# A change to a kernel

A Trainium2 kernel in raw Bass for eight cores. Each change is traced through the code before it is run; then its result is given, and at the end why.

## The inputs

From the reference program:

~~~python
kernel_name = 'mk_sandwich_d1_jaxref_2048_ff61f4'
~~~

The reference program's inputs, by name, type and shape, before any split over the cores:

~~~text
L0_attn_hidden_states: float32 [2, 4096, 2048]
L0_attn_wq: float32 [2048, 2048]
L0_attn_bq: float32 [2048]
L0_attn_wk: float32 [2048, 2048]
L0_attn_bk: float32 [2048]
L0_attn_wv: float32 [2048, 2048]
L0_attn_bv: float32 [2048]
L0_attn_wo: float32 [2048, 2048]
L0_attn_bo: float32 [2048]
L0_ffn_W1: float32 [8192, 2048]
L0_ffn_W2: float32 [2048, 8192]
L0_ffn_W3: float32 [8192, 2048]
~~~

## The kernel

This version passes the check below. Parts that the changes do not touch are left out, as marked.

~~~python
import numpy as np
import ml_dtypes
import contextlib
import concourse.bass as bass
import concourse.mybir as mybir
from concourse.bass_utils import run_bass_kernel_spmd
F32 = mybir.dt.float32
BF16 = mybir.dt.bfloat16
AF = mybir.ActivationFunctionType
ALU = mybir.AluOpType
bfloat16 = ml_dtypes.bfloat16
N_CORES = 8
D = 2048
HF = 8192
NH = 16
DH = 128
SB = 4096
SP = 1024
TAU = SB // 128
EXP_SHIFT = -12.0
EXP_SCALE = float(1.0 / np.sqrt(DH))
EPS = 1e-5
KB = 1024
CHUNKS = ([(n, kind, i) for n in range(3) for kind in "kv" for i in range(4) if (n, kind, i) != (0, "v", 0)]
          + [(3, "v", i) for i in range(4)] + [(3, "qk", 0)])
NC = len(CHUNKS)
DUOS = [(c, i) for c, (n, kind, x) in enumerate(CHUNKS) for i in range(2 if kind == "v" else 1)]
ND = len(DUOS)
FIRST = [min(d for d in range(ND) if DUOS[d][0] == c) for c in range(NC)]
LAST = [max(d for d in range(ND) if DUOS[d][0] == c) for c in range(NC)]
POS = [min(c for c in range(NC) if CHUNKS[c][0] == n) for n in range(4)]
GROUP = [1, 2, 3, 0]
PM, CP, EV = 14, 8, 6
NB = 14
NF = 32
FM = 14
def pair_blocks(w, half):
    n = w.shape[0] // (2 * half)
    t = w.T.reshape(2, 8, 128, n, 2, half).transpose(3, 2, 4, 0, 1, 5)
    return np.ascontiguousarray(t.reshape(n, 128, 32 * half))
# ... lines 41 to 56 left out
def build_program():
    nc = bass.Bass("TRN2", target_bir_lowering=False)
    x_all = nc.dram_tensor("x_all", [SB, D], F32, kind="ExternalInput").ap()
    wqb = nc.dram_tensor("wqb", [8, 128, 4096], F32, kind="ExternalInput").ap()
    wkb = nc.dram_tensor("wkb", [8, 128, 4096], F32, kind="ExternalInput").ap()
    wvb = nc.dram_tensor("wvb", [4, 128, 8192], F32, kind="ExternalInput").ap()
    wob = nc.dram_tensor("wob", [4, 128, 8192], F32, kind="ExternalInput").ap()
    w13 = nc.dram_tensor("w13", [NF, 128, 8192], F32, kind="ExternalInput").ap()
    w2b = nc.dram_tensor("w2b", [16, 128, 8192], F32, kind="ExternalInput").ap()
    bcols = nc.dram_tensor("bcols", [128, 48], F32, kind="ExternalInput").ap()
    brow = nc.dram_tensor("brow", [1, D], F32, kind="ExternalInput").ap()
    consts = nc.dram_tensor("consts", [128, 256], BF16, kind="ExternalInput").ap()
    out = nc.dram_tensor("out", [SP, D], F32, kind="ExternalOutput").ap()
    wk_bf = nc.dram_tensor("wk_bf", [8, 128, 4096], BF16).ap()
    wv_bf = nc.dram_tensor("wv_bf", [4, 128, 8192], BF16).ap()
    wo_bf = nc.dram_tensor("wo_bf", [4, 128, 8192], BF16).ap()
    kd = nc.dram_tensor("kd", [NH, 128, 3072], BF16).ap()
    vd = nc.dram_tensor("vd", [NH, 128, SB], BF16).ap()
    rsd = nc.dram_tensor("rsd", [NH, SP], F32).ap()
    yd = nc.dram_tensor("yd", [SP, D], F32).ap()
    hd = nc.dram_tensor("hd", [64, 128, SP], BF16).ap()
    od = nc.dram_tensor("od", [SP, D], F32).ap()
    sb_const = nc.alloc_sbuf_tensor("sb_const", [128, 8], F32)
# ... lines 80 to 82 left out
    sb_ident = nc.alloc_sbuf_tensor("sb_ident", [128, 128], BF16)
    sb_h128 = nc.alloc_sbuf_tensor("sb_h128", [128, 128], BF16)
    sb_bcol = nc.alloc_sbuf_tensor("sb_bcol", [128, 48], F32)
    sb_ones = nc.alloc_sbuf_tensor("sb_ones", [128, 2], BF16)
    sb_st = nc.alloc_sbuf_tensor("sb_st", [128, 64], F32)
    sb_rc = nc.alloc_sbuf_tensor("sb_rc", [128, 16], F32)
    sb_sh = nc.alloc_sbuf_tensor("sb_sh", [128, 8], F32)
    BASE = 17664
    def at(name, cols, dtype, off):
        return nc.alloc_sbuf_tensor_at(name, [128, cols], dtype, offset=BASE + int(off * KB))
    XB = [at(f"XB{i}", 16 * SP, BF16, 32 * i) for i in range(2)]
    T = at("T", 3 * 4096, BF16, 64)
# ... lines 95 to 100 left out
    attnT = at("attnT", NH * SP, BF16, 0)
# ... lines 102 to 106 left out
    QT = [at(f"QT{i}", SP, BF16, 164 + 2 * i) for i in range(4)]
    K0 = [at(f"K0{i}", SP, BF16, (172, 174, 112, 114)[i]) for i in range(4)]
    VB = [at(f"VB{i}", SB, BF16, 176 + 8 * i) for i in range(2)]
    P = [at(f"P{i}", SP, BF16, 104 + 2 * i) for i in range(4)]
    R = [at(f"R{i}", SP, BF16, 136 + 2 * i) for i in range(7)]
    rinvb = at("rinvb", SP, F32, 198)
    Oun = [at("Oun0", SP, F32, 116), at("Oun1", SP, F32, 202)]
    Wo = at("Wo", 4 * 8192, BF16, 32)
    bo = at("bo", D, F32, 96)
    YB = at("YB", 16 * SP, BF16, 104)
    YT = at("YT", 3 * 4096, BF16, 136)
    ar = [at(f"ar{i}", D, F32, 160 + 8 * i) for i in range(2)]
    xo = at("xo", D, F32, 176)
    yn = at("yn", D, BF16, 184)
    uring = [at(f"uraw{i}", 8192, BF16, 16 * i) for i in range(3)]
    uraw = [at("ufirst", 8192, BF16, 190)] + [uring[f % 3] for f in range(1, NF)]
    uS = [at(f"uS{i}", 6144, BF16, 48 + 12 * i) for i in range(2)]
    us = [[at(f"us{z}{i}", 512, F32, 72 + 6 * z + 2 * i) for i in range(3)] for z in range(2)]
    gt = [at(f"gt{i}", 512, BF16, 84 + i) for i in range(4)]
    hp = [at(f"hp{i}", 512, BF16, 88 + i) for i in range(4)]
    HADDR = [92 + 2 * i for i in range(6)] + [160 + 2 * i for i in range(22)]
# ... lines 128 to 134 left out
    ROWS = (32, 16, 120, 48)
    ob = [at(f"ob{i}", D, F32, a) for i, a in enumerate(ROWS)]
    yb = [at(f"yb{i}", D, F32, a + 8) for i, a in enumerate(ROWS)]
    ps = [nc.alloc_psum_tensor(f"ps{i}", [128, 1024], F32) for i in range(4)]
    def bank(b):
        return ps[b // 2][:, (b % 2) * 512:(b % 2) * 512 + 512]
    WEAVE = ([("P1", (2 * k, 2 * k + 1)) for k in range(4)] + [("P2", (2 * k, 2 * k + 1)) for k in range(4)]
# ... lines 142 to 144 left out
    JOINS = ("P6", "P5", "P3", "P4")
    def weight_part(p, rw, sw, kj, w, off):
        if p in ("P1", "P2", "P4"):
            q = {"P1": 0, "P2": 1, "P4": 3}[p]
            return rw[:, off + q * 8 * w + kj * w:off + q * 8 * w + (kj + 1) * w]
        i = {"P5": 0, "P6": 1, "P7": 2, "P3": 3}[p]
        return sw[:, off + i * 8 * w + kj * w:off + i * 8 * w + (kj + 1) * w]
    def token_part(p, xb, t, kj, c0, n):
        if p in ("P5", "P6", "P4"):
            o = {"P5": 0, "P6": 1, "P4": 2}[p] * 4096 + kj * 512 + c0
            return t[:, o:o + n]
        half, far = {"P1": (0, 0), "P2": (1, 0), "P3": (1, 1), "P7": (0, 1)}[p]
        o = (half * 8 + kj) * SP + far * 512 + c0
        return xb[:, o:o + n]
# ... lines 159 to 183 left out
    BF_TOTAL = bf_count
    NS = len(stores)
# ... lines 186 to 197 left out
    NR = len(reloads)
    reload_at = {z: k for k, (z, kind, i) in enumerate(reloads)}
    hid_ap = {z: (hre[i] if kind == "re" else hslot[pool[i]]) for z, kind, i in reloads} | {(3, s): hslot[place[3, s]] for s in range(16)}
    UNITS = [(ch, g) for ch in range(3) for g in range(4)] + [(3, 1), (3, 2), (3, 0), (3, 3)]
    stack = contextlib.ExitStack()
    def sem(name):
        return stack.enter_context(nc.semaphore(name))
    with stack:
# ... lines 206 to 233 left out
        s_bc = sem("s_bc")
        s_be = sem("s_be")
        s_sc = sem("s_sc")
# ... lines 237 to 241 left out
        s_rc = sem("s_rc")
        s_rst = sem("s_rst")
        s_rb = sem("s_rb")
        s_oe = sem("s_oe")
        s_oa = sem("s_oa")
        s_nrm = sem("s_nrm")
        s_wc = sem("s_wc")
        s_wo = [sem(f"s_wo{i}") for i in range(4)]
        s_bo = sem("s_bo")
        s_xo = sem("s_xo")
        s_om = sem("s_om")
        s_oev = sem("s_oev")
        s_nmr = sem("s_nmr")
        s_y = sem("s_y")
        s_yst = [sem(f"s_yst{i}") for i in range(2)]
        s_yn = sem("s_yn")
        s_ytp = sem("s_ytp")
        s_ytev = sem("s_ytev")
        s_fT = sem("s_fT")
        s_ur = [sem(f"s_ur{i}") for i in range(3)]
        s_uf = sem("s_uf")
# ... lines 263 to 288 left out
        def x_row(m):
            return GROUP[m // 8] * SP + (m % 8) * 128
        def chunk_done(e, c):
            e.wait_ge(s_mm, PM * (LAST[c] + 1))
        def cast_load(c):
            n, kind, i = CHUNKS[c]
            return n == 0 or (n == 1 and kind == "v")
        cast_total = [16 * sum(1 for z in range(c + 1) if z % 2 == c % 2 and (cast_load(z) or CHUNKS[z][1] == "qk")) for c in range(NC)]
        plain_total = [16 * sum(1 for z in range(c + 1) if z % 2 == c % 2 and not cast_load(z)) for c in range(NC)]
        def raw_ready(e, c):
            if cast_total[c]:
                e.wait_ge(s_raw[c % 2], cast_total[c])
            if plain_total[c]:
                e.wait_ge(s_rawp[c % 2], plain_total[c])
        ws_total = [16 * sum(1 for z in range(c + 1) if z % 2 == c % 2 and ((CHUNKS[z][0] == 0 and CHUNKS[z][1] == "k") or (CHUNKS[z][0] == 1 and CHUNKS[z][1] == "v"))) for c in range(NC)]
        def keeps(c):
            n, kind, i = CHUNKS[c]
            return (n == 0 and kind == "k") or (n == 1 and kind == "v")
        def raw_free(e, c):
            if c >= 2:
                chunk_done(e, c - 2)
                if ws_total[c - 2]:
                    e.wait_ge(s_ws[c % 2], ws_total[c - 2])
        def store_done(e, c):
            e.wait_ge(s_st[c % 2], 16 * (c // 2 + 1))
        def up_weights(e, f):
            if f == 0:
                e.wait_ge(s_uf, 16)
            else:
                e.wait_ge(s_ur[f % 3], 16 * ((f + 2) // 3))
        def hst_done(e, k):
            e.wait_ge(s_hst[k % 4], 16 * (k // 4 + 1))
        with nc.Block() as block:
            @block.gpsimd
            def _(e):
                e.dma_start(out=raw[1][:, :], in_=wvb[0]).then_inc(s_rawv, 16)
                for c, (n, kind, i) in enumerate(CHUNKS):
                    if c == 0:
                        e.wait_ge(s_x[5], 16)
                    if c == 1:
# ... lines 329 to 342 left out
                for b in range(2, NB, 2):
# ... lines 344 to 348 left out
                    if b < 10:
                        for z in range(4):
                            e.wait_ge(s_sc, TAU * (b - 1) + 16 * z)
                            e.dma_start(out=wo_bf[b // 2 - 1, :, z * 2048:(z + 1) * 2048],
                                        in_=wob[b // 2 - 1, :, z * 2048:(z + 1) * 2048]).then_inc(s_wc, 16)
                e.wait_ge(s_wc, 16 * 16)
                e.wait_ge(s_pj, 7 * NB)
                e.dma_start(out=bo[:, :], in_=brow[0:1, :].partition_broadcast(128)).then_inc(s_bo, 16)
                for c in range(4):
                    for z in range(4):
                        e.wait_ge(s_sc, TAU * 14 + 4 * (4 * c + z))
                        e.dma_start(out=Wo[:, c * 8192 + z * 2048:c * 8192 + (z + 1) * 2048],
                                    in_=wo_bf[c, :, z * 2048:(z + 1) * 2048]).then_inc(s_wo[c], 16)
                e.wait_ge(s_nrm, NH)
                e.dma_start(out=uraw[0][:, :], in_=w13[0]).then_inc(s_uf, 16)
                for f in range(1, NF):
                    if f == 1:
                        e.wait_ge(s_om, 32)
                    elif f >= 4:
                        e.wait_ge(s_um, FM * (f - 2))
# ... lines 369 to 383 left out
            def _(e):
# ... lines 385 to 387 left out
                def load_x(m):
                    if m >= 6:
                        e.wait_ge(s_xn, max(z for z in range(m) if xbuf[z] == xbuf[m]) + 1)
                    r = x_row(m)
                    e.dma_start(out=xf[xbuf[m]][:, :], in_=x_all[r:r + 128, :]).then_inc(s_x[xbuf[m]], 16)
# ... lines 393 to 441 left out
                def load_k(b):
                    if b == 1:
                        chunk_done(e, NC - 1)
                    else:
                        e.wait_ge(s_pj, 7 * (b - 1))
                    e.dma_start(out=kraw[:, :], in_=wk_bf[b // 2 + 1]).then_inc(s_rk, 16)
                def inverse(h):
                    e.wait_ge(s_rc, h + 1)
                    e.dma_start(out=rsd[h].rearrange("(p s) -> p s", s=8), in_=sb_rc[:, (h % 2) * 8:(h % 2) * 8 + 8]).then_inc(s_rst, 16)
                    e.wait_ge(s_rst, 16 * (h + 1))
                    if h > 0:
                        e.wait_ge(s_nrm, h)
                    e.dma_start(out=rinvb[:, :], in_=rsd[h:h + 1, :].partition_broadcast(128)).then_inc(s_rb, 16)
                load_k(1)
# ... lines 456 to 513 left out
            def _(e):
                def transposes(m, src, s_done, s_free):
                    for jb in range(4):
                        if m > 0:
                            e.wait_ge(s_free, 4 * (m - 1) + jb + 1)
                        for u in range(4):
                            j = 4 * jb + u
                            last = e.matmul(bank(4 + jb)[:, u * 128:(u + 1) * 128], src[:, j * 128:(j + 1) * 128],
                                            sb_ident[:, :], start=(u == 0), stop=(u == 3))
                        last.then_inc(s_done, 1)
                def x_transposes(m):
                    e.wait_ge(s_xn, m + 1)
                    transposes(m, xn[m % 2], s_tp, s_tev)
                e.wait_ge(s_const, 16 * 3)
                def plain_values(m):
                    e.wait_ge(s_tev, 4 * (m + 1))
                    if m >= 4:
                        e.wait_ge(s_vpe, m - 3)
                    w = raw[1].ap().rearrange("p (f j n) -> p j f n", f=2, j=16)
                    for j in range(16):
                        last = e.matmul(bank(m % 4).rearrange("p (f n) -> p f n", f=2),
                                        XB[0][:, j * SP + m * 128:j * SP + (m + 1) * 128], w[:, j], start=(j == 0), stop=(j == 15))
                    last.then_inc(s_vp, 1)
# ... lines 537 to 601 left out
                def scores(m):
                    h, t = divmod(m, TAU)
                    if t == 0:
                        e.wait_ge(s_km[h % 2], 16 * (h // 2 + 1))
                        if h >= 2:
                            b = 2 * (h // 2) - 2
                            e.wait_ge(s_be, 3 * (b + 1))
                            e.wait_ge(s_bc, 4 * (b + 1))
                    if t == 24 and h >= 2:
                        b = 2 * (h // 2) - 1
                        e.wait_ge(s_be, 3 * (b + 1))
                        e.wait_ge(s_bc, 4 * (b + 1))
                    if m >= 2:
                        e.wait_ge(s_exp, m - 1)
                    left = km[h % 2][:, t * 128:(t + 1) * 128] if t < 24 else K0[h % 4][:, (t - 24) * 128:(t - 23) * 128]
                    for hh in range(2):
                        last = e.matmul(ps[m % 2][:, hh * 512:(hh + 1) * 512], left, QT[h % 4][:, hh * 512:(hh + 1) * 512],
                                        start=True, stop=True)
                    last.then_inc(s_sc, 1)
                def woven(b, t):
                    p, steps = WEAVE[t]
                    if steps[0] == 0:
                        if p == "P1":
                            if b % 2 == 0:
                                e.wait_ge(s_rq, 16 * (b // 2 + 1))
                            else:
                                e.wait_ge(s_rk, 16 * (b // 2 + 1))
                            if b > 0:
                                e.wait_ge(s_bc, 4 * b)
                        elif p == "P2":
                            if b > 0:
                                e.wait_ge(s_be, 3 * b)
                        elif p == "P6":
                            e.wait_ge(s_bS, 4 * b + 2)
                            e.wait_ge(s_bc, 4 * b + 1)
                        elif p == "P7":
                            e.wait_ge(s_bS, 4 * b + 3)
                            e.wait_ge(s_be, 3 * b + 1)
                            if b > 0:
                                e.wait_ge(s_rc, b)
                        elif p == "P5":
                            e.wait_ge(s_bc, 4 * b + 2)
                        elif p == "P3":
                            e.wait_ge(s_bS, 4 * b + 4)
                            e.wait_ge(s_bc, 4 * b + 3)
                        else:
                            e.wait_ge(s_be, 3 * b + 2)
                    if b % 2 == 0:
                        rw, sw = qraw[min(b, 1)], qS[min(b, 1)]
                    else:
                        rw, sw = kraw, kS
                    dst = bank(7 if p in ("P2", "P7", "P4") else 6)
                    for kj in steps:
                        last = e.matmul(dst, weight_part(p, rw, sw, kj, 128, 0), token_part(p, XB[1], T, kj, 0, 512),
                                        start=(p in ("P1", "P2", "P7") and kj == 0), stop=(kj == 7),
                                        skip_group_check=p in JOINS)
                    if steps[-1] == 7:
                        last.then_inc(s_pj, 1)
                def row_sums(h):
                    e.wait_ge(s_tree, 14 * (h + 1))
                    if h + 1 < NB:
                        e.wait_ge(s_be, 3 * (h + 1) + 1)
                    else:
                        e.wait_ge(s_be, 3 * NB)
                    if h >= 1:
                        e.wait_ge(s_rc, h)
                    f0 = 2 * (h % 2)
                    for f in range(2):
                        src = R[f0 + f].ap().rearrange("p (q s) -> p s q", s=8)
                        for s in range(8):
                            last = e.matmul(bank(7)[:, s:s + 1], src[:, s, :], sb_ones[:, 0:1],
                                            start=(f == 0 and s == 0), stop=(f == 1 and s == 7))
                    last.then_inc(s_rs, 1)
                def values(m):
                    h, t = divmod(m, TAU)
                    if t == 0:
                        e.wait_ge(s_vb[h % 2], 16 * (h // 2 + 1))
                        if h >= 1:
                            e.wait_ge(s_oe, h)
                            e.wait_ge(s_oa, h)
                    e.wait_ge(s_exp, m + 1)
                    for hh in range(2):
                        last = e.matmul(bank(4 + hh), VB[h % 2][:, t * 128:(t + 1) * 128], P[m % 4][:, hh * 512:(hh + 1) * 512],
                                        start=(t == 0), stop=(t == TAU - 1))
                    last.then_inc(s_pv, 1)
                scores(0)
                for m in range(NH * TAU):
                    h, t = divmod(m, TAU)
                    if m + 1 < NH * TAU:
                        scores(m + 1)
                    if h < NB:
                        woven(h, t)
                    if t == 10 and h >= 1:
                        row_sums(h - 1)
                    if m >= 1:
                        values(m - 1)
                values(NH * TAU - 1)
                def y_transposes(i):
                    e.wait_ge(s_yn, i + 1)
                    transposes(i, yn, s_ytp, s_ytev)
                def output_part(i, c, heads):
                    for k in heads:
                        last = e.matmul(bank(c), attnT[:, k * SP + i * 128:k * SP + (i + 1) * 128],
                                        Wo[:, c * 8192 + k * 512:c * 8192 + (k + 1) * 512], start=(k == 0), stop=(k == NH - 1))
                    return last
                for i in range(8):
                    if i == 0:
                        e.wait_ge(s_nrm, NH - 1)
                        for c in range(4):
                            if c == 2:
                                row_sums(NH - 1)
                            e.wait_ge(s_wo[c], 16 * 4)
                            output_part(0, c, range(NH - 1))
                        e.wait_ge(s_nrm, NH)
                        for c in range(4):
                            output_part(0, c, [NH - 1]).then_inc(s_om, 1)
                        e.wait_ge(s_oe, NH)
                        e.wait_ge(s_oa, NH)
                        e.wait_ge(s_rc, NH)
                    else:
                        for c in range(4):
                            if c == 1 and i >= 2:
                                y_transposes(i - 2)
                            e.wait_ge(s_oev, 4 * (i - 1) + c + 1)
                            output_part(i, c, range(NH)).then_inc(s_om, 1)
                y_transposes(6)
                def up_product(f, p, which, b):
                    sw = uS[f % 2]
                    rw = uraw[f]
                    for kj in range(8):
                        if p in ("P1", "P2", "P4", "P7"):
                            q = {"P1": 0, "P2": 1, "P7": 2, "P4": 3}[p]
                            left = rw[:, which * 4096 + q * 1024 + kj * 128:which * 4096 + q * 1024 + (kj + 1) * 128]
                        else:
                            q = {"P5": 0, "P6": 1, "P3": 2}[p]
                            left = sw[:, which * 3072 + q * 1024 + kj * 128:which * 3072 + q * 1024 + (kj + 1) * 128]
                        last = e.matmul(bank(b), left, token_part(p, YB, YT, kj, 0, 512),
                                        start=(p in ("P1", "P2", "P7") and kj == 0), stop=(kj == 7),
                                            skip_group_check=p in JOINS)
                    last.then_inc(s_um, 1)
                def hadamard(f):
                    for k in range(4):
                        e.wait_ge(s_uh, 4 * f + (1, 3, 4, 2)[k])
                        if f > 0:
                            e.wait_ge(s_he, 4 * (f - 1) + k + 1)
                        e.matmul(bank(4 + k), sb_h128[:, :], hp[k][:, :], start=True, stop=True).then_inc(s_hm, 1)
                for f in range(NF):
# ... lines 749 to 751 left out
                    else:
                        e.wait_ge(s_ytev, 16)
                        e.wait_ge(s_oev, 29)
                    up_product(f, "P1", 0, 0)
                    if f > 0:
                        e.wait_ge(s_uh, 4 * (f - 1) + 3)
                    else:
                        e.wait_ge(s_oev, 31)
                    up_product(f, "P1", 1, 2)
                    for w in range(2):
                        if f > 0:
                            e.wait_ge(s_ua, 6 * (f - 1) + 5 + w)
                        else:
                            e.wait_ge(s_oev, 30 + 2 * w)
                        up_product(f, "P2", w, 2 * w + 1)
                    if f == 0:
# ... lines 768 to 796 left out
                seen = set()
                def term(u, j, q, r, first, last):
                    g = UNITS[u][1]
                    tile = (q, 4 * g + j)
                    if tile not in seen:
                        seen.add(tile)
                        if q == 3:
                            e.wait_ge(s_bf, BF_TOTAL)
                        else:
                            k = reload_at[tile]
                            e.wait_ge(s_hr[k % 4], 16 * (k // 4 + 1))
                    return e.matmul(bank(r), hid_ap[tile][:, r * 128:(r + 1) * 128],
                                    comb[u][:, q * 2048 + j * 512:q * 2048 + (j + 1) * 512], start=first, stop=last)
# ... lines 810 to 851 left out
                def root(m):
                    b = (m % 2) * 32
                    e.wait_ge(s_var, m + 1)
                    e.activation(sb_st[:, b + 26:b + 27], sb_st[:, b + 25:b + 26], AF.Sqrt, bias=EPS).then_inc(s_std, 1)
                def columns(dst, jb, i):
                    return dst.ap().rearrange("p (j t) -> p j t", t=SP)[:, 4 * jb:4 * jb + 4, i * 128:(i + 1) * 128]
                def turned(m, dst, i, s_done, s_free):
                    for jb in range(4):
                        e.wait_ge(s_done, 4 * m + jb + 1)
                        e.copy(columns(dst, jb, i), bank(4 + jb).rearrange("p (j t) -> p j t", t=128)).then_inc(s_free, 1)
                e.wait_ge(s_memset, 4)
                e.wait_ge(s_const, 16 * 3)
                def values_out(m):
                    e.wait_ge(s_vp, m + 1)
                    e.copy(stg[1].ap().rearrange("p (h t k) -> p h t k", h=4, k=128)[:, :, m, :],
                           bank(m % 4).rearrange("p (h k) -> p h k", k=128)).then_inc(s_vpe, 1)
# ... lines 868 to 877 left out
                    def keep(which, j, p, b):
                        e.wait_ge(s_mm, PM * d + p + which + 1)
                        if d > 0:
                            e.wait_ge(s_ev, EV * (d - 1) + (1, 5, 3)[j] + which)
                        e.copy(sc[which][j][:, 0:width], bank(b)[:, 0:width]).then_inc(s_cp, 1)
# ... lines 883 to 955 left out
                def had_out(f):
                    q, p = divmod(f, 8)
                    if f == 0:
                        for z in range(2):
                            e.wait_ge(s_yst[z], 16 * 4)
                    for k in range(4):
                        tile, far = divmod(k, 2)
                        slot, after = made[q, 2 * p + tile]
                        e.wait_ge(s_hm, 4 * f + k + 1)
                        if far == 0 and after is not None:
                            hst_done(e, after)
                        e.copy(hslot[slot][:, far * 512:(far + 1) * 512], bank(4 + k)).then_inc(s_he, 1)
                for f in range(NF):
                    def keep_up(which, j, p, b):
                        e.wait_ge(s_um, FM * f + p + which + 1)
                        if f > 0:
                            if which == 0:
                                e.wait_ge(s_us, 4 * (f - 1) + (1, 4, 2)[j])
                            else:
                                e.wait_ge(s_uh, 4 * (f - 1) + (1, 4, 2)[j])
                        e.copy(us[which][j][:, :], bank(b)).then_inc(s_uc, 1)
                    def silu(k, src):
                        if f > 0:
                            e.wait_ge(s_uh, 4 * (f - 1) + (1, 3, 4, 2)[k])
                        e.activation(gt[k][:, :], src, AF.Silu).then_inc(s_us, 1)
# ... lines 981 to 1016 left out
            def _(e):
                count = [0]
                def ordered(inst):
                    inst.then_inc(s_dve, 1)
                    count[0] += 1
                    e.wait_ge(s_dve, count[0])
                def stats(m, src):
                    b = (m % 2) * 32
                    for i in range(4):
                        last = e.bn_stats(sb_st[:, b + i * 6:b + (i + 1) * 6], src[:, i * 512:(i + 1) * 512])
                    ordered(last)
                    e.bn_aggr(sb_st[:, b + 24:b + 26], sb_st[:, b:b + 24]).then_inc(s_var, 1)
                def inverse(m):
                    b = (m % 2) * 32
                    e.wait_ge(s_std, m + 1)
                    e.wait_ge(s_var, m + 1)
                    ordered(e.reciprocal(sb_st[:, b + 27:b + 28], sb_st[:, b + 26:b + 27]))
                def shift(m):
                    b = (m % 2) * 32
                    return e.tensor_scalar(sb_st[:, b + 28:b + 29], sb_st[:, b + 24:b + 25], sb_st[:, b + 27:b + 28], -1.0, ALU.mult, ALU.mult)
# ... lines 1037 to 1040 left out
                def x_stats(m):
                    e.wait_ge(s_x[xbuf[m]], 16 * (xuse[m] + 1))
                    stats(m, xf[xbuf[m]])
                def x_norm(m):
                    b = (m % 2) * 32
                    inverse(m)
                    if m >= 2:
                        e.wait_ge(s_tp, 4 * (m - 1))
                    e.tensor_scalar(xn[m % 2][:, :], xf[xbuf[m]][:, :], sb_st[:, b + 24:b + 25], sb_st[:, b + 27:b + 28],
                                    ALU.subtract, ALU.mult).then_inc(s_xn, 1)
# ... lines 1051 to 1064 left out
                def token_sums(xb, t, c0, n, s_sum, base):
                    b3 = xb.ap().rearrange("p (j t) -> p j t", t=SP)
                    t3 = t.ap().rearrange("p (q j t) -> p q j t", q=3, t=512)
                    b11, b12 = b3[:, 0:8, c0:c0 + n], b3[:, 0:8, 512 + c0:512 + c0 + n]
                    b21, b22 = b3[:, 8:16, c0:c0 + n], b3[:, 8:16, 512 + c0:512 + c0 + n]
                    t1, t2, t4 = (t3[:, q, :, c0:c0 + n] for q in range(3))
                    e.tensor_tensor(t1, b12, b11, ALU.subtract).then_inc(s_sum, 1)
                    e.wait_ge(s_sum, base + 1)
                    e.tensor_tensor(t2, b22, t1, ALU.subtract).then_inc(s_sum, 1)
                    e.tensor_tensor(b12, b22, b12, ALU.subtract).then_inc(s_sum, 1)
                    e.wait_ge(s_sum, base + 2)
                    e.tensor_tensor(t4, b21, t2, ALU.subtract).then_inc(s_sum, 1)
# ... lines 1077 to 1082 left out
                for d, (c, part) in enumerate(DUOS):
# ... lines 1084 to 1092 left out
                    def total(which, j, p):
# ... lines 1094 to 1097 left out
                        if kind == "v":
                            h0, t = (0, 2 * part + which) if j == 0 else (2, 2 * part + which + (4 if j == 1 else 0))
                            dst = stg[c % 2].ap().rearrange("p (h t k) -> p h t k", h=4, k=128)[:, h0:h0 + 2, t, :]
                            e.tensor_tensor(dst, src.rearrange("p (h k) -> p h k", k=128), kept.rearrange("p (h k) -> p h k", k=128),
                                            ALU.add).then_inc(s_ev, 1)
                            return
                        second, far = (j > 0), (512 if j == 1 else 0)
# ... lines 1105 to 1108 left out
                        else:
                            dst = (QT if which == 0 else K0)[second][:, far:far + 512]
                            bias = sb_bcol[:, 16 * which + second:16 * which + second + 1]
                        e.scalar_tensor_tensor(dst, src, bias, kept, ALU.add, ALU.add).then_inc(s_ev, 1)
                    if c >= 2 and kind != "qk" and d == FIRST[c]:
                        store_done(e, c - 2)
# ... lines 1115 to 1131 left out
                def block_sums(b):
                    if b % 2 == 0:
                        rw, sw = qraw[min(b, 1)], qS[min(b, 1)]
                        e.wait_ge(s_rq, 16 * (b // 2 + 1))
                    else:
                        rw, sw = kraw, kS
                        e.wait_ge(s_rk, 16 * (b // 2 + 1))
                    if b >= 3:
                        e.wait_ge(s_pj, 7 * (b - 1))
                    a, s = rw.ap().rearrange("p (q n) -> p q n", q=4), sw.ap().rearrange("p (q n) -> p q n", q=4)
                    e.tensor_tensor(s[:, 0, :], a[:, 2, :], a[:, 3, :], ALU.add).then_inc(s_bS, 1)
                    e.wait_ge(s_bS, 4 * b + 1)
                    e.tensor_tensor(s[:, 1, :], s[:, 0, :], a[:, 0, :], ALU.subtract).then_inc(s_bS, 1)
                    e.tensor_tensor(s[:, 2, :], a[:, 0, :], a[:, 2, :], ALU.subtract).then_inc(s_bS, 1)
                    e.wait_ge(s_bS, 4 * b + 2)
                    e.tensor_tensor(s[:, 3, :], a[:, 1, :], s[:, 1, :], ALU.subtract).then_inc(s_bS, 1)
                def block_total(b, j):
                    e.wait_ge(s_pj, 7 * b + (2, 5, 7)[j])
                    e.wait_ge(s_bc, 4 * b + (1, 3, 2)[j])
                    hd0 = 2 * (b // 2) + 2 + (j > 0)
                    dst, bc = (QT, 0) if b % 2 == 0 else (K0, 16)
                    far = 512 if j == 1 else 0
                    e.scalar_tensor_tensor(dst[hd0 % 4][:, far:far + 512], bank(7), sb_bcol[:, bc + hd0:bc + hd0 + 1],
                                           sc[0][(0, 2, 1)[j]][:, :], ALU.add, ALU.add).then_inc(s_be, 1)
                def out_half(h):
                    e.wait_ge(s_pv, TAU * (h + 1))
                    if h >= 2:
                        e.wait_ge(s_nrm, h - 1)
                    e.tensor_copy(Oun[h % 2][:, 0:512], bank(4)).then_inc(s_oe, 1)
                def normalise(h):
                    e.wait_ge(s_rb, 16 * (h + 1))
                    e.wait_ge(s_oe, h + 1)
                    e.wait_ge(s_oa, h + 1)
                    ordered(e.tensor_tensor(Oun[h % 2][:, :], Oun[h % 2][:, :], rinvb[:, :], ALU.mult))
                    e.tensor_scalar_add(attnT[:, h * SP:(h + 1) * SP], Oun[h % 2][:, :], sb_bcol[:, 32 + h:33 + h]).then_inc(s_nrm, 1)
                def recip(h):
                    e.wait_ge(s_rs, h + 1)
                    if h >= 2:
                        e.wait_ge(s_rst, 16 * (h - 1))
                    e.reciprocal(sb_rc[:, (h % 2) * 8:(h % 2) * 8 + 8], bank(7)[:, 0:8]).then_inc(s_rc, 1)
                e.wait_ge(s_memset, 4)
                block_sums(0)
                tree = [0]
                for h in range(NH):
                    f0, f1 = R[2 * (h % 2)], R[2 * (h % 2) + 1]
                    ra, rb, rd = R[4], R[5], R[6]
                    def pair(dst, i):
                        m = h * TAU + 2 * i
                        e.wait_ge(s_exp, m + 2)
                        e.wait_ge(s_tree, tree[0])
                        e.tensor_tensor(dst[:, :], P[m % 4][:, :], P[(m + 1) % 4][:, :], ALU.add).then_inc(s_pair, 1)
                    def fold(dst, src):
                        e.wait_ge(s_pair, pairs_done)
                        e.wait_ge(s_tree, tree[0])
                        e.tensor_tensor(dst[:, :], dst[:, :], src[:, :], ALU.add).then_inc(s_tree, 1)
                        tree[0] += 1
                    for i in range(16):
# ... lines 1189 to 1210 left out
                            block_total(h, 0)
                        if i == 4 and h >= 1:
                            recip(h - 1)
                        if i == 8 and h + 1 < NB:
                            block_sums(h + 1)
                        if i == 10 and h < NB:
                            block_total(h, 1)
                        if i == 13 and h >= 1:
                            normalise(h - 1)
                recip(NH - 1)
                normalise(NH - 1)
                def y_quarters(i):
                    c0 = (i - 4) * 128
                    b3 = YB.ap().rearrange("p (j t) -> p j t", t=SP)
                    t3 = YT.ap().rearrange("p (q j t) -> p q j t", q=3, t=512)
                    b11, b12 = b3[:, 0:8, c0:c0 + 128], b3[:, 0:8, 512 + c0:640 + c0]
                    b21, b22 = b3[:, 8:16, c0:c0 + 128], b3[:, 8:16, 512 + c0:640 + c0]
                    return b11, b12, b21, b22, [t3[:, q, :, c0:c0 + 128] for q in range(3)]
                def first_sums(i):
                    e.wait_ge(s_ytev, 4 * (i + 1))
                    b11, b12, b21, b22, t = y_quarters(i)
                    e.tensor_tensor(t[0], b12, b11, ALU.subtract).then_inc(s_fT, 1)
                    e.wait_ge(s_fT, 2 * (i - 4) + 1)
                    e.tensor_tensor(t[1], b22, t[0], ALU.subtract).then_inc(s_fT, 1)
                def last_sums(i):
                    b11, b12, b21, b22, t = y_quarters(i)
                    e.wait_ge(s_fT, 2 * (i - 4) + 2)
                    e.tensor_tensor(b12, b22, b12, ALU.subtract).then_inc(s_fT, 1)
                    e.tensor_tensor(t[2], b21, t[1], ALU.subtract).then_inc(s_fT, 1)
                e.wait_ge(s_bo, 16)
                for i in range(8):
                    n1, n2 = 32 + 2 * i, 33 + 2 * i
                    b = (n1 % 2) * 32
                    a = ar[i % 2]
                    if i >= 2:
                        e.wait_ge(s_yst[i % 2], 16 * (i // 2))
                        e.wait_ge(s_yn, i - 1)
                    for c in range(4):
                        e.wait_ge(s_om, 4 * i + c + 1)
                        e.tensor_tensor(a[:, c * 512:(c + 1) * 512], bank(c), bo[:, c * 512:(c + 1) * 512], ALU.add).then_inc(s_oev, 1)
                        if c >= 1:
                            e.wait_ge(s_oev, 4 * i + c)
                            e.bn_stats(sb_st[:, b + (c - 1) * 6:b + c * 6], a[:, (c - 1) * 512:c * 512])
                    e.wait_ge(s_oev, 4 * i + 4)
                    ordered(e.bn_stats(sb_st[:, b + 18:b + 24], a[:, 1536:2048]))
                    e.bn_aggr(sb_st[:, b + 24:b + 26], sb_st[:, b:b + 24]).then_inc(s_var, 1)
                    inverse(n1)
                    e.wait_ge(s_xo, 16 * (i + 1))
                    e.scalar_tensor_tensor(a[:, :], a[:, :], sb_st[:, b + 27:b + 28], xo[:, :], ALU.mult, ALU.add).then_inc(s_y, 1)
                    e.tensor_scalar(sb_sh[:, i:i + 1], sb_st[:, b + 24:b + 25], sb_st[:, b + 27:b + 28], 1.0, ALU.mult, ALU.mult)
                    e.wait_ge(s_y, i + 1)
# ... lines 1262 to 1266 left out
                def up_parts(f, w):
                    a = uraw[f][:, w * 4096:(w + 1) * 4096].rearrange("p (q n) -> p q n", q=4)
                    s = uS[f % 2][:, w * 3072:(w + 1) * 3072].rearrange("p (q n) -> p q n", q=3)
                    return a, s
                def first_parts(f):
                    if f >= 2:
                        e.wait_ge(s_um, FM * (f - 1))
                    up_weights(e, f)
                    for w in range(2):
                        a, s = up_parts(f, w)
                        e.tensor_tensor(s[:, 0, :], a[:, 2, :], a[:, 3, :], ALU.add).then_inc(s_uS, 1)
                        e.wait_ge(s_uS, 8 * f + 2 * w + 1)
                        e.tensor_tensor(s[:, 1, :], s[:, 0, :], a[:, 0, :], ALU.subtract).then_inc(s_uS, 1)
                def last_parts(f):
                    for w in range(2):
                        a, s = up_parts(f, w)
                        e.wait_ge(s_uS, 8 * f + 2 * w + 2)
                        e.tensor_tensor(a[:, 2, :], a[:, 0, :], a[:, 2, :], ALU.subtract).then_inc(s_uS, 1)
                    e.wait_ge(s_uS, 8 * f + 4)
                    for w in range(2):
                        a, s = up_parts(f, w)
                        e.tensor_tensor(s[:, 2, :], a[:, 1, :], s[:, 1, :], ALU.subtract).then_inc(s_uS, 1)
                bf = [0]
                def butterflies(w):
                    for sa, sb, sp, need, made_by in moves[w]:
                        e.wait_ge(s_he, 4 * made_by + 4)
                        if max(need, bf[0] - 2) > 0:
                            e.wait_ge(s_bf, max(need, bf[0] - 2))
                        a, b, t = hslot[sa][:, :], hslot[sb][:, :], hslot[sp][:, :]
                        e.tensor_tensor(t, a, b, ALU.subtract).then_inc(s_bf, 1)
                        e.tensor_tensor(a, a, b, ALU.add).then_inc(s_bf, 1)
                        bf[0] += 2
                def up_total(f, which, j, p):
                    e.wait_ge(s_um, FM * f + p + which + 1)
                    e.wait_ge(s_uc, 6 * f + (1, 5, 3)[j] + which)
                    kept = us[which][(0, 2, 1)[j]]
                    e.tensor_tensor(kept[:, :], bank(2 * which + 1), kept[:, :], ALU.add).then_inc(s_ua, 1)
                def gated(f, k, s_need, lin):
                    e.wait_ge(s_us, 4 * f + s_need)
                    if f > 0:
                        e.wait_ge(s_hm, 4 * (f - 1) + k + 1)
                    e.tensor_tensor(hp[k][:, :], gt[k][:, :], lin, ALU.mult).then_inc(s_uh, 1)
                def combine(u):
# ... lines 1310 to 1312 left out
                    c = [cm[:, q * 2048:(q + 1) * 2048] for q in range(4)]
                    e.tensor_tensor(c[0], w[0], w[1], ALU.add).then_inc(s_cb, 1)
                    e.tensor_tensor(c[1], w[0], w[1], ALU.subtract).then_inc(s_cb, 1)
                    e.wait_ge(s_cb, 8 * u + 2)
                    e.tensor_tensor(w[0], w[2], w[3], ALU.add).then_inc(s_cb, 1)
                    e.tensor_tensor(w[1], w[2], w[3], ALU.subtract).then_inc(s_cb, 1)
                    e.wait_ge(s_cb, 8 * u + 3)
# ... lines 1320 to 1322 left out
                    e.wait_ge(s_cb, 8 * u + 5)
                    e.tensor_tensor(c[0], c[0], w[0], ALU.add).then_inc(s_cb, 1)
                    e.wait_ge(s_cb, 8 * u + 6)
                    e.tensor_tensor(c[1], c[1], w[1], ALU.add).then_inc(s_cb, 1)
                first_sums(5)
                first_sums(6)
# ... lines 1329 to 1355 left out
                def comb_free(u):
                    v = 12 if u == 15 else u - 2
                    if v in (3, 7, 11):
                        e.wait_ge(s_dm, 8 * (v // 4 + 1))
                    else:
                        e.wait_ge(s_dk, [x for x in range(16) if x % 4 != 3 and x < 14].index(v) + 1)
                def row_stats(k):
                    ch, r = divmod(k, 8)
                    e.wait_ge(s_de, k + 1)
                    e.bn_stats(sb_dst[:, r * 24 + ch * 6:r * 24 + ch * 6 + 6], dstg[k % 4][:, :]).then_inc(s_dbn, 1)
# ... lines 1366 to 1390 left out
def _hadamard(n):
    M = np.array([[1.0]], dtype=np.float64)
    while M.shape[0] < n:
        M = np.block([[M, M], [M, -M]])
    return M
def kernel(L0_attn_hidden_states, L0_attn_wq, L0_attn_bq, L0_attn_wk,
# ... lines 1397 to 1399 left out
    B, S, _ = x.shape
    def f32(a):
        return np.asarray(a, dtype=np.float32)
    def columns(a):
        return f32(a).reshape(NH, 128).T
# ... lines 1405 to 1428 left out
~~~

## The check

Each version is built for the chip and then run in the instruction-level simulator with its race detector on. The run must end, and the outputs must be finite and agree with the reference within bounds. A version can fail by a data race, a semaphore race, a deadlock, NaN or inf, wrong values, a read of memory that it has not written, or a refusal by the build. The simulator fills memory that was never written with NaN and refuses most reads of bytes that still belong to an earlier tile. The race detector takes semaphore waits and drains, with what follows from them, as order. Queue order serves between TensorE's matmuls and transposes, except in the row-tile case below; on another engine it does not order a compute instruction's write after an earlier compute instruction's read, whatever the distance. It also counts as data races, when nothing orders them, two engines on one PSUM bank and 32-partition quadrant, reads included; two matmuls from different row tiles of one tiling mode into one bank and quadrant; and two Pool instructions in which different Q7 cores both read or both write the same 16 partitions, the cores being counted from each operand's start partition. A wait on an engine's compute instruction covers its earlier compute instructions. Most reads of SBUF or PSUM bytes last written under another tensor's name are refused, padding included.

## Change 1, to the kernel above

~~~diff
--- before.py
+++ after.py
@@ -113,6 +113,7 @@
     Oun = [at("Oun0", SP, F32, 116), at("Oun1", SP, F32, 202)]
     Wo = at("Wo", 4 * 8192, BF16, 32)
     bo = at("bo", D, F32, 96)
+    early = [at(f"early{c}", 512, F32, 120 + 2 * c) for c in range(4)]
     YB = at("YB", 16 * SP, BF16, 104)
     YT = at("YT", 3 * 4096, BF16, 136)
     ar = [at(f"ar{i}", D, F32, 160 + 8 * i) for i in range(2)]
@@ -250,6 +251,8 @@
         s_bo = sem("s_bo")
         s_xo = sem("s_xo")
         s_om = sem("s_om")
+        s_pm = sem("s_pm")
+        s_pe = sem("s_pe")
         s_oev = sem("s_oev")
         s_nmr = sem("s_nmr")
         s_y = sem("s_y")
@@ -316,6 +319,10 @@
                 e.wait_ge(s_uf, 16)
             else:
                 e.wait_ge(s_ur[f % 3], 16 * ((f + 2) // 3))
+        BEGIN = 14 * TAU + 10
+        EARLY = 13
+        def output_bank(i, c):
+            return bank((6, 4, 5, 7)[c] if i == 1 else c)
         def hst_done(e, k):
             e.wait_ge(s_hst[k % 4], 16 * (k // 4 + 1))
         with nc.Block() as block:
@@ -356,7 +363,7 @@
                 e.dma_start(out=bo[:, :], in_=brow[0:1, :].partition_broadcast(128)).then_inc(s_bo, 16)
                 for c in range(4):
                     for z in range(4):
-                        e.wait_ge(s_sc, TAU * 14 + 4 * (4 * c + z))
+                        e.wait_ge(s_sc, TAU * 14 + (z if c == 0 else 3 * (4 * c + z) - 8))
                         e.dma_start(out=Wo[:, c * 8192 + z * 2048:c * 8192 + (z + 1) * 2048],
                                     in_=wo_bf[c, :, z * 2048:(z + 1) * 2048]).then_inc(s_wo[c], 16)
                 e.wait_ge(s_nrm, NH)
@@ -657,7 +664,29 @@
                                         skip_group_check=p in JOINS)
                     if steps[-1] == 7:
                         last.then_inc(s_pj, 1)
+                def early_output(m):
+                    c, k = divmod(m - BEGIN, EARLY)
+                    if k == 0:
+                        e.wait_ge(s_wo[c], 16 * 4)
+                        if c < 2:
+                            e.wait_ge(s_bc, 4 * NB)
+                            e.wait_ge(s_be, 3 * NB)
+                            e.wait_ge(s_nrm, EARLY)
+                        else:
+                            e.wait_ge(s_pe, c - 1)
+                        if c == 1:
+                            e.wait_ge(s_rc, 14)
+                        if c == 3:
+                            e.wait_ge(s_rc, 15)
+                    x = e.matmul(bank(6 + c % 2), attnT[:, k * SP:k * SP + 128], Wo[:, c * 8192 + k * 512:c * 8192 + (k + 1) * 512],
+                                 start=(k == 0), stop=(k == EARLY - 1))
+                    if k == EARLY - 1:
+                        x.then_inc(s_pm, 1)
                 def row_sums(h):
+                    if h == 14:
+                        e.wait_ge(s_pe, 2)
+                    if h == 15:
+                        e.wait_ge(s_pe, 4)
                     e.wait_ge(s_tree, 14 * (h + 1))
                     if h + 1 < NB:
                         e.wait_ge(s_be, 3 * (h + 1) + 1)
@@ -691,6 +720,8 @@
                         scores(m + 1)
                     if h < NB:
                         woven(h, t)
+                    elif BEGIN <= m < BEGIN + 4 * EARLY:
+                        early_output(m)
                     if t == 10 and h >= 1:
                         row_sums(h - 1)
                     if m >= 1:
@@ -701,29 +732,33 @@
                     transposes(i, yn, s_ytp, s_ytev)
                 def output_part(i, c, heads):
                     for k in heads:
-                        last = e.matmul(bank(c), attnT[:, k * SP + i * 128:k * SP + (i + 1) * 128],
-                                        Wo[:, c * 8192 + k * 512:c * 8192 + (k + 1) * 512], start=(k == 0), stop=(k == NH - 1))
+                        last = e.matmul(output_bank(i, c), attnT[:, k * SP + i * 128:k * SP + (i + 1) * 128],
+                                        Wo[:, c * 8192 + k * 512:c * 8192 + (k + 1) * 512],
+                                        start=(k == (EARLY if i == 0 else 0)), stop=(k == NH - 1))
                     return last
-                for i in range(8):
-                    if i == 0:
-                        e.wait_ge(s_nrm, NH - 1)
-                        for c in range(4):
-                            if c == 2:
-                                row_sums(NH - 1)
-                            e.wait_ge(s_wo[c], 16 * 4)
-                            output_part(0, c, range(NH - 1))
-                        e.wait_ge(s_nrm, NH)
-                        for c in range(4):
-                            output_part(0, c, [NH - 1]).then_inc(s_om, 1)
-                        e.wait_ge(s_oe, NH)
-                        e.wait_ge(s_oa, NH)
-                        e.wait_ge(s_rc, NH)
-                    else:
-                        for c in range(4):
-                            if c == 1 and i >= 2:
-                                y_transposes(i - 2)
-                            e.wait_ge(s_oev, 4 * (i - 1) + c + 1)
-                            output_part(i, c, range(NH)).then_inc(s_om, 1)
+                e.wait_ge(s_nrm, NH - 1)
+                for c in range(4):
+                    output_part(0, c, range(EARLY, NH - 1))
+                e.wait_ge(s_pe, 3)
+                output_part(1, 0, range(NH - 1))
+                e.wait_ge(s_oe, NH)
+                e.wait_ge(s_oa, NH)
+                output_part(1, 1, range(NH - 1))
+                row_sums(NH - 1)
+                output_part(1, 2, range(NH - 1))
+                e.wait_ge(s_rc, NH)
+                output_part(1, 3, range(NH - 1))
+                e.wait_ge(s_nrm, NH)
+                for i in range(2):
+                    for c in range(4):
+                        output_part(i, c, [NH - 1]).then_inc(s_om, 1)
+                for i in range(2, 8):
+                    for c in range(4):
+                        if c == 1:
+                            e.wait_ge(s_oev, 8)
+                            y_transposes(i - 2)
+                        e.wait_ge(s_oev, 4 * (i - 1 if i > 2 else 0) + c + 1)
+                        output_part(i, c, range(NH)).then_inc(s_om, 1)
                 y_transposes(6)
                 def up_product(f, p, which, b):
                     sw = uS[f % 2]
@@ -1171,6 +1206,10 @@
                     e.reciprocal(sb_rc[:, (h % 2) * 8:(h % 2) * 8 + 8], bank(7)[:, 0:8]).then_inc(s_rc, 1)
                 e.wait_ge(s_memset, 4)
                 block_sums(0)
+                def early_out(c):
+                    e.wait_ge(s_bo, 16)
+                    e.wait_ge(s_pm, c + 1)
+                    e.tensor_tensor(early[c][:, :], bank(6 + c % 2), bo[:, c * 512:(c + 1) * 512], ALU.add).then_inc(s_pe, 1)
                 tree = [0]
                 for h in range(NH):
                     f0, f1 = R[2 * (h % 2)], R[2 * (h % 2) + 1]
@@ -1217,6 +1256,11 @@
                             block_total(h, 1)
                         if i == 13 and h >= 1:
                             normalise(h - 1)
+                        if h >= 14:
+                            for c in range(4):
+                                if (BEGIN + EARLY * (c + 1) - 14 * TAU) // 2 + 1 == 16 * (h - 14) + i:
+                                    early_out(c)
+                early_out(3)
                 recip(NH - 1)
                 normalise(NH - 1)
                 def y_quarters(i):
@@ -1237,7 +1281,7 @@
                     e.wait_ge(s_fT, 2 * (i - 4) + 2)
                     e.tensor_tensor(b12, b22, b12, ALU.subtract).then_inc(s_fT, 1)
                     e.tensor_tensor(t[2], b21, t[1], ALU.subtract).then_inc(s_fT, 1)
-                e.wait_ge(s_bo, 16)
+                e.wait_ge(s_pe, 4)
                 for i in range(8):
                     n1, n2 = 32 + 2 * i, 33 + 2 * i
                     b = (n1 % 2) * 32
@@ -1247,7 +1291,8 @@
                         e.wait_ge(s_yn, i - 1)
                     for c in range(4):
                         e.wait_ge(s_om, 4 * i + c + 1)
-                        e.tensor_tensor(a[:, c * 512:(c + 1) * 512], bank(c), bo[:, c * 512:(c + 1) * 512], ALU.add).then_inc(s_oev, 1)
+                        bias = early[c][:, :] if i == 0 else bo[:, c * 512:(c + 1) * 512]
+                        e.tensor_tensor(a[:, c * 512:(c + 1) * 512], output_bank(i, c), bias, ALU.add).then_inc(s_oev, 1)
                         if c >= 1:
                             e.wait_ge(s_oev, 4 * i + c)
                             e.bn_stats(sb_st[:, b + (c - 1) * 6:b + c * 6], a[:, (c - 1) * 512:c * 512])
~~~

### Trace

**Step 1. Hunks in order.**
- `early[0..3]`: four [128,512] F32 tensors at offsets 120, 122, 124 and 126 KiB.
- New semaphores `s_pm` and `s_pe`.
- `BEGIN = 14*32+10 = 458`, `EARLY = 13`. `output_bank` maps row tile 1 to banks 6, 4, 5, 7 and the others to bank c.
- Pool queue: looser `s_sc` thresholds for the `Wo` loads.
- TensorE: `early_output(m)` on banks 6/7, and two `s_pe` waits in `row_sums`.
- Main loop: the early call for m 458..509.
- Output section rewritten: tile 0 keeps heads 13..15, tile 1 goes on banks 6, 4, 5, 7, and tiles 2..7 are looped.
- VectorE: `early_out(c)`, its places in the tree loop, and `early_out(3)` after it.
- `s_bo` wait replaced by `s_pe >= 4`. The first tile adds `early[c]` instead of `bo`.

**Step 2. Do the new bytes collide?** `early` spans 120–128 KiB. Printed neighbours in use during heads 14 and 15 are `Oun0` at 116–120 and `R` from 136. `YB` covers 104–136, so it overlaps.
- `YB` is first written by the ScalarE copies of `y_transposes(0)`. TensorE issues those transposes after `e.wait_ge(s_oev, 8)`, and the four reads of `early` carry `s_oev` 1..4. That closes the later side.
- Earlier side: some tensors are declared in left-out lines. `early_out(0)` waits `s_pm >= 1`, and the matmul behind it followed all woven matmuls in TensorE order plus `s_bc 56` and `s_be 42`. The `block_sums` reads carry `s_bS` increments, which the last woven block awaited. So weight and product buffers are covered.
- Could `km`, still live in head 15, lie there? Two `km` tensors of 3072 BF16 columns take 12 KiB, and 150–164 is free among the printed names in use in head 15; the exact offset is not printed. Nothing printed shows a clash.

**Step 3. Wo thresholds.** c=0 waits 448..451. c=1 uses 3·(4+z)−8: 452, 455, 458, 461. c=2 ends at 473, c=3 at 485.
- Consumers: c=0 at m=458, c=1 at 471, c=2 at 484, c=3 at 497. Before each, `scores(m+1)` has been issued, so the counts can reach 460, 473, 486 and 499. No cycle.
- Is an overwrite newly exposed by the looser numbers? The queue already waited `s_pj 98`, the last woven matmul, so reads of `XB[1]` and `T` at 32–88 are over. The `wo_bf` writes are behind `s_wc 256`.
- Each `s_wo[c]` is awaited at 64, all four DMAs. The Trainium skill's DMA page says only the full count means landed, and 64 is the full count.

**Step 4. Banks 6 and 7 during heads 14 and 15.** c=0 runs m=458..470 in bank 6; c=1 471..483 in bank 7; c=2 484..496 in bank 6; c=3 497..509 in bank 7.
- c=0 waits `s_bc 56` and `s_be 42`: both woven banks are evacuated.
- `row_sums(13)` comes at m=458 in bank 7. c=1 waits `s_rc 14`, which is `recip(13)`.
- c=2 waits `s_pe 1`: `early_out(0)` has read bank 6.
- `row_sums(14)` comes at m=490 in bank 7 with `s_pe 2`, so c=1's sum is read before the bits are cleared. It falls inside c=2's group, but that is bank 6.
- c=3 waits `s_pe 2` and `s_rc 15`. `row_sums(15)` waits `s_pe 4`.

The skill's PSUM page says a `first_mm` clears the whole bank's bits. Each clear here meets a finished and read group, so nothing is lost.

**Step 5. Does `attnT` hold heads 0..12?** `s_nrm >= 13` means `normalise(12)`, issued in head 13 at i=13. Columns k·SP..+128 for k 0..12 are written, and later normalises write other heads' columns. Closed.

**Step 6. Can the two engines lock?** VectorE positions from `(BEGIN+13(c+1)-448)//2+1`: c=0 gives 12, c=1 gives 19, c=2 gives 25, c=3 gives 32, which no i reaches, hence the explicit call afterwards.
- Position 12: `early_out(0)` needs m=470. `exp(470)` reuses the P slot of m=466, read by pair 9, already issued. TensorE needs `s_rc 14` only at 471, and that is position 4.
- Position 19: needs m=483. c=2's wait `s_pe 1` is from position 12.
- Position 20: `recip(14)` needs `row_sums(14)` at m=490, which needs `s_pe 2` from position 19 and head 14's tree. `exp(489)` needs pair 18. It proceeds.
- Position 25: needs m=496. c=3 at 497 needs positions 19 and 20.
- After the loop: `early_out(3)` needs m=509, which depends on none of the following VectorE work.

The `s_bc 56` wait at 458: a block's four copies already had to precede the next block's first woven step, so they sit well before `exp(458)`. `row_sums(13)` itself awaits `s_be 42` at the same m.

**Step 7. Output section.** `values(511)` waited `s_exp 512`, so scores in banks 0–3 are read before `output_part(0, c, range(13, 15))` starts there with k=13 as first.
- Tile 1: bank 6 after `s_pe 3`; banks 4 and 5 after `s_oe 16` and `s_oa 16`; bank 7 after `row_sums(15)` and `s_rc 16`.
- `out_half(15)` is not in the printed post-loop code, where `early_out(3)`, `recip(15)` and `normalise(15)` stand together. Its call is in left-out lines ahead of them, so `s_oe 16` does not depend on them.
- Then `recip(15)` needs `row_sums(15)`, which needs `s_pe 4` from the preceding `early_out(3)`. Then `s_nrm 16`. No cycle.
- Eight open groups occupy eight different banks. The final k=15 adds to each and posts `s_om` 1..8 in tile order, as VectorE awaits.

**Step 8. Tiles 2..7.** Tile 2, c=0 waits `s_oev 1`, which frees bank 0 from tile 0. At c=1 `s_oev 8` frees banks 4–7 before `y_transposes(0)`, which has no `s_free` wait. Then c=1..3 wait 2..4, already met.
- Tile 3, c=0 waits 9, the read of tile 2 in bank 0. Tile 7, c=3 waits 28. Total `s_om` is 32, matching the Pool queue's wait.
- Does `s_oev 8` wait on those transposes? In tile 1's trip VectorE does the four adds behind waits on `s_om` and its own `s_oev` only, so the adds need no transpose of tile 0. Tile 0 is also exempt from the `s_yst` and `s_yn` waits. Closed.

**Step 9. VectorE operands and values.** `early_out` takes one PSUM and one SBUF input, F32, all from partition 0, legal by the skill's PSUM page. `bo` is awaited through `s_bo`. The read of `early[c]` comes after `e.wait_ge(s_pe, 4)`, so the same-engine read-after-write is fenced. Tile 0 sums heads 0..12 plus bias in `early`, then heads 13..15: every head once and the bias once. Tile 1 uses heads 0..15 plus `bo`.

**Step 10. Weighing.** No fault has followed from a printed line. The riskiest access is the reuse of bank 7 by c=1, `row_sums(14)`, c=3, `row_sums(15)` and tile 1; the `s_rc` 14/15/16 and `s_pe` 2/4 waits close it. The residual doubt is what the left-out declarations place at 120–128 KiB. The forecast is a pass.

Verdict before the run: it passes the check (chance of passing: 88 in 100).

### Result

The version passed the check. It also gave the right result on a Trainium2 chip.

## Why change 1 passed

A near version deadlocked:

~~~text
DeadlockException: Deadlock detected!
simulate(): machine quiescent with 5 timeline(s) still parked — deadlock:
  Core 0: DVE waits for PE, PE waits for DVE.
  Core 0: DVE is stuck at I-27997 (EventSemaphore, just before kernel.py:1206): s_rs (Sem146) is 13 and must be >= 14. PE I-11917 (Matmult, kernel.py:701) would add 1, but comes 20 instructions after I-11897, where PE is stuck; 2 more instructions would add to it.
  Core 0: PE is stuck at I-11897 (EventSemaphore, just before kernel.py:681): s_nrm (Sem152) is 13 and must be >= 14. DVE I-28057 (TensorScalarPtr, kernel.py:1201) would add 1, but comes 60 instructions after I-27997, where DVE is stuck; 2 more instructions would add to it.
[cut]
~~~

From that version to this one (the hunks that bear on the fault; 3 others are left out):

~~~diff
--- before.py
+++ after.py
@@ -672,5 +672,5 @@
                             e.wait_ge(s_bc, 4 * NB)
                             e.wait_ge(s_be, 3 * NB)
-                            e.wait_ge(s_nrm, 14)
+                            e.wait_ge(s_nrm, EARLY)
                         else:
                             e.wait_ge(s_pe, c - 1)
@@ -721,5 +721,5 @@
                     if h < NB:
                         woven(h, t)
-                    elif m >= BEGIN:
+                    elif BEGIN <= m < BEGIN + 4 * EARLY:
                         early_output(m)
                     if t == 10 and h >= 1:
@@ -735,9 +735,9 @@
                         last = e.matmul(output_bank(i, c), attnT[:, k * SP + i * 128:k * SP + (i + 1) * 128],
                                         Wo[:, c * 8192 + k * 512:c * 8192 + (k + 1) * 512],
-                                        start=(k == (EARLY[c] if i == 0 else 0)), stop=(k == NH - 1))
+                                        start=(k == (EARLY if i == 0 else 0)), stop=(k == NH - 1))
                     return last
                 e.wait_ge(s_nrm, NH - 1)
                 for c in range(4):
-                    output_part(0, c, range(EARLY[c], NH - 1))
+                    output_part(0, c, range(EARLY, NH - 1))
                 e.wait_ge(s_pe, 3)
                 output_part(1, 0, range(NH - 1))
@@ -1259,5 +1259,5 @@
                         if h >= 14:
                             for c in range(4):
-                                if (BEGIN + 14 * c + EARLY[c] - 14 * TAU) // 2 + 1 == 16 * (h - 14) + i:
+                                if (BEGIN + EARLY * (c + 1) - 14 * TAU) // 2 + 1 == 16 * (h - 14) + i:
                                     early_out(c)
                 early_out(3)
~~~

The easiest place to break is the first step of `early_output`, at m = 458. It waits on `s_nrm` before `row_sums(13)`, which the main loop issues later in the same trip (`if t == 10 and h >= 1:`). `normalise(13)` runs in head 14 at i = 13, after `recip(13)` at i = 4, which waits for that very `row_sums(13)`.

The near version waited `e.wait_ge(s_nrm, 14)`. Its message shows this cycle. PE is stuck at I-11897 with `s_nrm` 13, needing 14. DVE is stuck at I-27997 with `s_rs` 13, needing 14. The Matmult I-11917 that would add to `s_rs` comes 20 instructions after PE's stuck wait, and I-28057, which would raise `s_nrm`, comes 60 after DVE's.

With `EARLY = 13` the line is `e.wait_ge(s_nrm, EARLY)`. Count 13 comes from `normalise(12)`, in head 13 at i = 13, resting on `row_sums(12)` at m = 426, already issued. Only heads 0 to 12 are then read, and `range(EARLY, NH - 1)` adds heads 13 and 14 later. The rule, from the code and the message: an in-order stream cannot wait for a count that depends on its own later instruction.

The trace in hindsight. The forecast was right. Step 5 decided it, by tying `s_nrm >= 13` to `normalise(12)` "issued in head 13 at i=13"; 13 heads, 0 to 12, recount correctly. Step 6 recounts correctly too (positions 12, 19, 25 and 32), but its lock check covers `s_rc`, `s_pe`, `s_bc` and `s_be` and leaves out the `s_nrm` wait, the one place where the near version locked. Step 2 rested on left-out declarations for 120 to 128 KiB and guessed at `km`; step 7 rested on a left-out call of `out_half(15)`. The pass settles both doubts for this simulator run, and the right chip result stands beside it.

To carry over. When matmuls are moved ahead into a queue that also produces the sums behind a normalisation, trace each new wait's count back to its last producer, and check that this producer does not need an instruction issued later in the waiting queue.
